# A change to a kernel

A Trainium2 kernel in Tile for eight cores. Each change is traced through the code before it is run; then its result is given, and at the end why.

## The inputs

From the reference program:

~~~python
kernel_name = 'mk_adaln_d1_jaxref_r4_e501ff'
_drawn_inputs = setup_float32
def setup_float32(seed: int=0):
    np.random.seed(seed)
    _w = jnp.asarray
    def _L0_attn_setup():
        import jax, jax.numpy as jnp
        import numpy as np
        N_HEAD = 16
        key = jax.random.key(0)
        k1, k2, k3 = jax.random.split(key, 3)
        B, T, C = (4, 512, 512)
        x = jax.random.normal(k1, (B, T, C), dtype=jnp.float32)
        W_attn = jax.random.normal(k2, (3 * C, C), dtype=jnp.float32) * 0.02
        W_proj = jax.random.normal(k3, (C, C), dtype=jnp.float32) * 0.02
        return {'x': x, 'W_attn': W_attn, 'W_proj': W_proj}
    _L0_attn_in = _L0_attn_setup()
    def _L0_ffn_setup():
        import jax, jax.numpy as jnp
        import numpy as np
        B, P = (32, 64)
        DIMS = [512, 1024, 1024, 512]
        key = jax.random.key(0)
        ks = jax.random.split(key, 7)
        def lin(k, fan_out, fan_in):
            s = 1.0 / np.sqrt(fan_in)
            return jax.random.uniform(k, (fan_out, fan_in), jnp.float32, -s, s)
        return {'classifier_input': jax.random.normal(ks[0], (B, P, DIMS[0]), jnp.float32), 'W1': lin(ks[1], DIMS[1], DIMS[0]), 'b1': jax.random.uniform(ks[2], (DIMS[1],), jnp.float32, -0.02, 0.02), 'W2': lin(ks[3], DIMS[2], DIMS[1]), 'b2': jax.random.uniform(ks[4], (DIMS[2],), jnp.float32, -0.02, 0.02), 'W3': lin(ks[5], DIMS[3], DIMS[2]), 'b3': jax.random.uniform(ks[6], (DIMS[3],), jnp.float32, -0.02, 0.02)}
    _L0_ffn_in = _L0_ffn_setup()
    _L0_c = _w((lambda *s: np.random.randn(*s).astype(np.float32) * 0.05)(8, 512))
    _L0_wmod = _w((lambda *s: np.random.randn(*s).astype(np.float32) * 0.05)(512, 6 * 512) * 512 ** (-0.5))
    _d = {'L0_attn_x': _L0_attn_in['x'], 'L0_attn_W_attn': _L0_attn_in['W_attn'], 'L0_attn_W_proj': _L0_attn_in['W_proj'], 'L0_ffn_W1': _L0_ffn_in['W1'], 'L0_ffn_b1': _L0_ffn_in['b1'], 'L0_ffn_W2': _L0_ffn_in['W2'], 'L0_ffn_b2': _L0_ffn_in['b2'], 'L0_ffn_W3': _L0_ffn_in['W3'], 'L0_ffn_b3': _L0_ffn_in['b3'], 'L0_c': _L0_c, 'L0_wmod': _L0_wmod}
    _x0 = _d['L0_attn_x']
    _d['L0_attn_x'] = jax.random.normal(jax.random.fold_in(jax.random.key(0), 1), (8, 512, 512), dtype=_x0.dtype)
    del _x0
    return _d
def setup_float32(seed=0):
    import zlib
    import numpy as np
    out = dict(_drawn_inputs(seed))
    spreads = {}
    factors = {'L0_attn_W_attn': 8.0,
     'L0_attn_W_proj': 8.0,
     'L0_ffn_W1': 10.56,
     'L0_ffn_b1': 64.0,
     'L0_ffn_b2': 64.0,
     'L0_ffn_b3': 63.723,
     'L0_ffn_W2': 2.973}
    for name, (base, spread) in spreads.items():
        noise = np.random.default_rng([zlib.crc32(name.encode()), seed]).standard_normal(out[name].shape)
        drawn = base * np.exp(spread * noise) if base else spread * noise
        out[name] = jnp.asarray(drawn.astype(out[name].dtype))
    for name, factor in factors.items():
        out[name] = (out[name] * factor).astype(out[name].dtype)
    return out
def setup_inputs():
    return {k: jnp.asarray(v).astype(jnp.bfloat16) for k, v in setup_float32(0).items()}
~~~

## The kernel

This version passes the check below.

~~~python
import concourse.bass as bass
import concourse.tile as tile
from concourse import mybir
from concourse.libnrt import PhysicalAddress, TRN2_NUM_CORES_PER_NODE
from concourse.replica_groups import (
    get_dma_mask_from_physical,
    logical_to_physical_core_id,
)
F32 = mybir.dt.float32
BF16 = mybir.dt.bfloat16
ALU = mybir.AluOpType
ACT = mybir.ActivationFunctionType
AX = mybir.AxisListType
ENG = mybir.EngineType
P = 128
BATCH = ("core_a", "core_b", "hbm")
NG = {0: 4, 1: 2, 2: 1, 3: 1}
SCALE = float(32.0 ** -0.5)
GAP = object()
def input_shard_spec():
    return {
        "L0_attn_x": (BATCH, None, None),
        "L0_c": (BATCH, None),
    }
def rank0_route(arm):
    node, rank = arm.pa.node_id, arm.logical % 8
    mine = arm.logical % TRN2_NUM_CORES_PER_NODE
    phys0 = logical_to_physical_core_id(mine - rank, node)
    me = logical_to_physical_core_id(mine, node)
    target = PhysicalAddress.from_phys(phys0, node_id=node)
    mask = get_dma_mask_from_physical(me, phys0)
    return rank, target.pnc, target.rid, mask
def kernel(tc, ins, outs):
    nc = tc.nc
    x = ins["L0_attn_x"][0]
    c = ins["L0_c"]
    wat, wpr = ins["L0_attn_W_attn"], ins["L0_attn_W_proj"]
    w1, w2, w3 = ins["L0_ffn_W1"], ins["L0_ffn_W2"], ins["L0_ffn_W3"]
    b1, b2, b3 = ins["L0_ffn_b1"], ins["L0_ffn_b2"], ins["L0_ffn_b3"]
    wmod = ins["L0_wmod"]
    out = outs[0]
    V, S, G, T = nc.vector, nc.scalar, nc.gpsimd, nc.tensor
    from contextlib import ExitStack
    with ExitStack() as ctx:
        cp = ctx.enter_context(tc.sbuf_pool(name="const", bufs=1))
        wk = ctx.enter_context(tc.sbuf_pool(name="work", bufs=2))
        ps = ctx.enter_context(tc.psum_pool(name="ps", bufs=5))
        pg = ctx.enter_context(tc.psum_pool(name="pg", bufs=3))
        S.preload_act_table_set("natural_log_exp_and_others")
        x_sb = cp.tile([P, 4, 512], BF16, name="x_sb")
        c_sb = cp.tile([P, 4], BF16, name="c_sb")
        S.dma_start(out=c_sb[:], in_=c[0, :].rearrange("(k p) -> p k", p=P))
        for i in range(4):
            nc.sync.dma_start(out=x_sb[:, i, :], in_=x[i * P:(i + 1) * P, :])
        wm = cp.tile([P, 4, 3072], BF16, name="wm")
        wmr = wmod.rearrange("(k p) j -> p k j", p=P)
        for j in (0, 512):
            nc.sync.dma_start(out=wm[:, :, j:j + 512], in_=wmr[:, :, j:j + 512])
        waT = cp.tile([P, 4, 1536], BF16, name="waT")
        wpT = cp.tile([P, 4, 512], BF16, name="wpT")
        w1T = cp.tile([P, 4, 1024], BF16, name="w1T")
        w2T = cp.tile([P, 8, 1024], BF16, name="w2T")
        w3T = cp.tile([P, 8, 512], BF16, name="w3T")
        for f0, f1 in ((0, 256), (512, 768), (1024, 1536), (256, 512), (768, 1024)):
            nc.sync.dma_start_transpose(out=waT[:, :, f0:f1], in_=wat[f0:f1, :])
        b_sb = cp.tile([20, P], BF16, name="b_sb")
        nc.sync.dma_start(out=b_sb[0:8, :], in_=b1.rearrange("(k p) -> k p", p=P))
        nc.sync.dma_start(out=b_sb[8:16, :], in_=b2.rearrange("(k p) -> k p", p=P))
        nc.sync.dma_start(out=b_sb[16:20, :], in_=b3.rearrange("(k p) -> k p", p=P))
        nc.sync.dma_start(out=wm[:, :, 1024:3072], in_=wmr[:, :, 1024:3072])
        nc.sync.dma_start_transpose(out=wpT[:], in_=wpr[:, :])
        for f in range(2):
            nc.sync.dma_start_transpose(
                out=w1T[:, :, f * 512:(f + 1) * 512], in_=w1[f * 512:(f + 1) * 512, :])
        for f in range(4):
            nc.sync.dma_start_transpose(
                out=w2T[:, :, f * 256:(f + 1) * 256], in_=w2[f * 256:(f + 1) * 256, :])
        for f in range(2):
            nc.sync.dma_start_transpose(
                out=w3T[:, :, f * 256:(f + 1) * 256], in_=w3[f * 256:(f + 1) * 256, :])
        ident = cp.tile([P, P], BF16, name="ident")
        G.memset(ident[:], 0.0)
        G.affine_select(out=ident[:], in_=ident[:], compare_op=ALU.not_equal, fill=1.0,
                        base=0, pattern=[[-1, P]], channel_multiplier=1)
        zero = cp.tile([P, 512], BF16, name="zero")
        V.memset(zero[:], 0.0)
        warm = ps.tile([P, 512], F32, name="warm", tag="s")
        for k in range(20):
            T.matmul(warm[:], lhsT=zero[:, 0:P], rhs=zero[:], start=True, stop=True)
        eps = cp.tile([P, 1], F32, name="eps")
        V.memset(eps[:], 1e-5)
        one = cp.tile([P, 1], F32, name="one")
        V.memset(one[:], 1.0)
        mhalf = cp.tile([P, 4], F32, name="mhalf")
        G.memset(mhalf[:], -0.5)
        ones = cp.tile([P, P], BF16, name="ones")
        V.memset(ones[:], 1.0)
        M = []
        for i in range(4):
            m = cp.tile([P, P], BF16, name=f"M{i}")
            V.memset(m[:], 0.0)
            M.append(m)
        ca = wk.tile([P, 4], F32, name="ca")
        S.activation(ca[:], c_sb[:], ACT.Abs)
        S.activation(ca[:], ca[:], ACT.Exp, scale=-1.0)
        S.activation(ca[:], ca[:], ACT.Ln, bias=one[:])
        th = wk.tile([P, 4], F32, name="th")
        V.scalar_tensor_tensor(out=th[:], in0=c_sb[:], scalar=0.0, in1=ca[:], op0=ALU.min, op1=ALU.subtract)
        S.activation(th[:], th[:], ACT.Exp)
        V.tensor_tensor(out=th[:], in0=th[:], in1=c_sb[:], op=ALU.mult)
        sc = cp.tile([P, 3, 4], BF16, name="sc")
        for q in range(3):
            V.tensor_copy(out=sc[:, q, :], in_=th[:])
            if q < 2:
                V.tensor_tensor(out=th[:], in0=th[:], in1=sc[:, q, :], op=ALU.subtract)
        md = cp.tile([P, 24], F32, name="md")
        def mod_cols(j0, j1):
            mp = pg.tile([P, j1 - j0, 3], F32, name="mp", tag="g")
            for j in range(j0, j1):
                for k in range(4):
                    T.matmul(mp[:, j - j0, :], lhsT=wm[:, k, j * P:(j + 1) * P],
                             rhs=sc[:, :, k], start=(k == 0), stop=(k == 3))
            V.tensor_reduce(out=md[:, j0:j1], in_=mp[:], axis=AX.X, op=ALU.add)
        def layernorm(src, dst, w):
            n = len(src)
            st = wk.tile([P, n, 6], F32, name="st" + w)
            mv = wk.tile([P, n, 2], F32, name="mv" + w)
            for k in range(n):
                V.bn_stats(out=st[:, k, :], in_=src[k])
                V.bn_aggr(out=mv[:, k, :], in_=st[:, k, :])
            rs = wk.tile([P, n], F32, name="rs" + w)
            S.activation(rs[:], mv[:, :, 1], ACT.Ln, bias=eps[:])
            S.activation(rs[:], rs[:], ACT.Exp, scale=-0.5)
            for k in range(n):
                V.tensor_scalar(out=dst[k], in0=src[k], scalar1=mv[:, k, 0:1], scalar2=rs[:, k:k + 1],
                                op0=ALU.subtract, op1=ALU.mult)
        xn = cp.tile([P, 4, 512], BF16, name="xn")
        for i in (0, 2):
            layernorm([x_sb[:, i, :], x_sb[:, i + 1, :]], [xn[:, i, :], xn[:, i + 1, :]], "1")
        mod_cols(0, 8)
        V.tensor_scalar(out=md[:, 4:8], in0=md[:, 4:8], scalar1=1.0, scalar2=None, op0=ALU.add)
        h1T = cp.tile([P, 4, 512], BF16, name="h1T")
        for ct in range(4):
            tp = ps.tile([P, 512], BF16, name="tp", tag="s")
            for i in range(4):
                T.transpose(tp[:, i * P:(i + 1) * P], xn[:, i, ct * P:(ct + 1) * P], ident[:])
            if ct % 2:
                S.activation(h1T[:, ct, :], tp[:], ACT.Identity, bias=md[:, ct:ct + 1], scale=md[:, 4 + ct:5 + ct])
            else:
                V.tensor_scalar(out=h1T[:, ct, :], in0=tp[:], scalar1=md[:, 4 + ct:5 + ct],
                                scalar2=md[:, ct:ct + 1], op0=ALU.mult, op1=ALU.add)
        maskn = cp.tile([P, P], BF16, name="maskn")
        G.memset(maskn[:], 0.0)
        G.affine_select(out=maskn[:], in_=maskn[:], compare_op=ALU.is_ge, fill=-1e30,
                        base=0, pattern=[[-1, P]], channel_multiplier=1)
        maskT = cp.tile([P, P], BF16, name="maskT")
        G.memset(maskT[:], 0.0)
        G.affine_select(out=maskT[:], in_=maskT[:], compare_op=ALU.is_ge, fill=-1e30,
                        base=0, pattern=[[1, P]], channel_multiplier=-1)
        sel4 = cp.tile([P, 4], BF16, name="sel4")
        G.memset(sel4[:], 0.0)
        for r in range(4):
            G.affine_select(out=sel4[:], in_=sel4[:], compare_op=ALU.not_equal, fill=-1.0,
                            base=-32 * r, pattern=[[-1, 4]], channel_multiplier=1)
        sel = cp.tile([P, 4, P], BF16, name="sel")
        G.tensor_copy(out=sel[:], in_=sel4[:, :, None].to_broadcast([P, 4, P]))
        QT = cp.tile([P, 4, 512], BF16, name="QT")
        KT = cp.tile([P, 4, 512], BF16, name="KT")
        vsb = cp.tile([P, 4, 512], BF16, name="vsb")
        def qk(g):
            for ft, dst in ((g, QT), (4 + g, KT)):
                qp = pg.tile([P, 512], F32, name="qp", tag="g")
                for ct in range(4):
                    T.matmul(qp[:], lhsT=waT[:, ct, ft * P:(ft + 1) * P], rhs=h1T[:, ct, :],
                             start=(ct == 0), stop=(ct == 3))
                    if ct < 3:
                        yield 0.27
                evac(dst[:, g, :], qp[:])
                yield 0.27
        def vproj(i):
            vp = pg.tile([P, 512], F32, name="vp", tag="g")
            for ct in range(4):
                T.matmul(vp[:], lhsT=h1T[:, ct, i * P:(i + 1) * P], rhs=waT[:, ct, 1024:1536],
                         start=(ct == 0), stop=(ct == 3))
                if ct < 3:
                    yield 0.27
            evac(vsb[:, i, :], vp[:])
            yield 0.27
        flip = [0]
        def evac(dst, src):
            flip[0] ^= 1
            if flip[0]:
                S.activation(dst, src, ACT.Copy)
            else:
                V.tensor_copy(out=dst, in_=src)
        gb_sb = cp.tile([P, 3, 512], BF16, name="gb_sb")
        wpS = cp.tile([P, 4, 512], BF16, name="wpS")
        w3S = cp.tile([P, 8, 512], BF16, name="w3S")
        w1S = cp.tile([P, 4, 1024], BF16, name="w1S")
        bT = cp.tile([P, 20], F32, name="bT")
        b1T = cp.tile([P, 8], F32, name="b1T")
        def fold_gates():
            bp = pg.tile([P, 20], BF16, name="bp", tag="g")
            T.transpose(bp[:], b_sb[:], ident[0:20, 0:20])
            V.tensor_copy(out=bT[:], in_=bp[:])
            yield 0.1
            for half in (0, 1):
                mp = pg.tile([P, 8, 3], F32, name="mp", tag="g")
                j0 = 8 + 8 * half
                for j in range(j0, j0 + 8):
                    for k in range(4):
                        T.matmul(mp[:, j - j0, :], lhsT=wm[:, k, j * P:(j + 1) * P],
                                 rhs=sc[:, :, k], start=(k == 0), stop=(k == 3))
                    if j % 4 == 3:
                        yield 0.5
                V.tensor_reduce(out=md[:, j0:j0 + 8], in_=mp[:], axis=AX.X, op=ALU.add)
            yield GAP
            V.tensor_scalar(out=md[:, 16:20], in0=md[:, 16:20], scalar1=1.0, scalar2=None, op0=ALU.add)
            gate = cp.tile([P, 12], F32, name="gate")
            md2 = md[:, 8:24].rearrange("p (a b) -> p a b", b=4)[:, 0:4:3, :]
            ab = wk.tile([P, 2, 4], F32, name="ab")
            sg = wk.tile([P, 2, 4], F32, name="sg")
            V.tensor_scalar(out=ab[:], in0=md2, scalar1=-1.0, scalar2=0.25, op0=ALU.mult, op1=ALU.max)
            V.tensor_scalar(out=sg[:], in0=md2, scalar1=0.0, scalar2=2.0, op0=ALU.is_ge, op1=ALU.mult)
            V.tensor_tensor(out=ab[:], in0=ab[:], in1=md2, op=ALU.max)
            V.scalar_tensor_tensor(out=gate[:, 0:8].rearrange("p (a b) -> p a b", b=4), in0=sg[:], scalar=-1.0,
                                   in1=ab[:], op0=ALU.add, op1=ALU.mult)
            V.tensor_tensor(out=gate[:, 8:12], in0=gate[:, 4:8], in1=bT[:, 16:20], op=ALU.mult)
            yield GAP
            dgs = []
            for q in range(3):
                for ct in range(4):
                    dg = wk.tile([P, P], BF16, name="dg", bufs=12)
                    V.tensor_scalar(out=dg[:], in0=ident[:], scalar1=gate[:, q * 4 + ct:q * 4 + ct + 1], scalar2=None, op0=ALU.mult)
                    dgs.append(dg)
                yield GAP
            for q in range(3):
                gp = pg.tile([P, 512], F32, name="gp", tag="g")
                for ct in range(4):
                    T.matmul(gp[:, ct * P:(ct + 1) * P], lhsT=ones[:], rhs=dgs[q * 4 + ct][:], start=True, stop=True)
                S.activation(gb_sb[:, q, :], gp[:], ACT.Copy)
                yield 0.27
                yield GAP
            for ct in range(4):
                V.tensor_tensor(out=wpS[:, ct, :], in0=wpT[:, ct, :], in1=gb_sb[:, 0, :], op=ALU.mult)
        def fold_w1():
            sbr = wk.tile([P, 4], BF16, name="sbr")
            V.tensor_copy(out=sbr[:], in_=md[:, 12:16])
            for k in range(2):
                yield GAP
            b1p = pg.tile([P, 8], F32, name="b1p", tag="g")
            for ft in range(8):
                for ct in range(4):
                    T.matmul(b1p[:, ft:ft + 1], lhsT=w1T[:, ct, ft * P:(ft + 1) * P], rhs=sbr[:, ct:ct + 1],
                             start=(ct == 0), stop=(ct == 3))
                if ft % 4 == 3:
                    yield 0.5
            V.tensor_tensor(out=b1T[:], in0=b1p[:], in1=bT[:, 0:8], op=ALU.add)
            for ct in range(4):
                yield GAP
                V.tensor_scalar(out=w1S[:, ct, :], in0=w1T[:, ct, :], scalar1=md[:, 16 + ct:17 + ct], scalar2=None, op0=ALU.mult)
            for hh in range(2):
                G.tensor_tensor(out=w3S[:, hh * 4:hh * 4 + 4, :], in0=w3T[:, hh * 4:hh * 4 + 4, :],
                                in1=gb_sb[:, 1:2, :].to_broadcast([P, 4, 512]), op=ALU.mult)
        aT = [cp.tile([P, 4, P], BF16, name=f"aT{i}") for i in range(4)]
        def att_scores(i, g0, rs):
            ng = NG[i]
            tiles = {r: ps.tile([P, ng, (i + 1) * P], F32, name="sq", tag="s") for r in rs}
            for r in rs:
                T.matmul(tiles[r][:, :, i * P:(i + 1) * P], lhsT=ident[:], rhs=maskn[:, None, :].to_broadcast([P, ng, P]),
                         start=True, stop=False, skip_group_check=True)
            for gi in range(ng):
                for r in rs:
                    pr = slice(32 * r, 32 * r + 32)
                    T.matmul(tiles[r][:, gi, :], lhsT=QT[pr, g0 + gi, i * P:(i + 1) * P],
                             rhs=KT[pr, g0 + gi, 0:(i + 1) * P], start=False, stop=(gi == ng - 1), skip_group_check=True)
            for r in rs:
                V.tensor_reduce(out=M[i][:, 32 * r + g0:32 * r + g0 + ng], in_=tiles[r][:], axis=AX.X, op=ALU.max)
        def att_max(i):
            mp = ps.tile([P, P], BF16, name="mtp", tag="s")
            T.transpose(mp[:], M[i][:], ident[:])
            mT = wk.tile([P, P], BF16, name="mT", bufs=3)
            V.tensor_copy(out=mT[:], in_=mp[:])
            return mT
        def att_probs(i, g0, mT):
            ng, n = NG[i], i + 1
            tiles = [ps.tile([P, ng, n, P], F32, name="sk", tag="s") for r in range(4)]
            for r in range(4):
                T.matmul(tiles[r][:, :, i, :], lhsT=ident[:], rhs=maskT[:, None, :].to_broadcast([P, ng, P]),
                         start=True, stop=False, skip_group_check=True)
            for gi in range(ng):
                for j in range(n):
                    for r in range(4):
                        pr = slice(32 * r, 32 * r + 32)
                        T.matmul(tiles[r][:, gi, j, :], lhsT=KT[pr, g0 + gi, j * P:(j + 1) * P],
                                 rhs=QT[pr, g0 + gi, i * P:(i + 1) * P],
                                 start=False, stop=False, skip_group_check=True)
            for gi in range(ng):
                for r in range(4):
                    pr = slice(32 * r, 32 * r + 32)
                    T.matmul(tiles[r][:, gi, :, :], lhsT=sel[pr, g0 + gi, :],
                             rhs=mT[pr, None, :].to_broadcast([32, n, P]),
                             start=False, stop=(gi == ng - 1), skip_group_check=True)
            PT = wk.tile([P, 4, ng, n, P], BF16, name="PT")
            for r in range(4):
                S.activation(PT[:, r], tiles[r][:], ACT.Exp, scale=SCALE)
            return PT
        def att_out(i, g0, PT):
            ng, n = NG[i], i + 1
            nsub = min(ng, 2)
            for s0 in range(0, ng, nsub):
                av = pg.tile([P, 2, nsub, P], F32, name="av", tag="g")
                for kind in (1, 0):
                    for gi in range(nsub):
                        for j in range(n):
                            for r in range(4):
                                h = (g0 + s0 + gi) * 4 + r
                                lhsT = ones[:, 0:32] if kind else vsb[:, j, h * 32:(h + 1) * 32]
                                T.matmul(av[32 * r:32 * r + 32, kind, gi, :], lhsT=lhsT,
                                         rhs=PT[:, r, s0 + gi, j, :], start=(j == 0), stop=(j == n - 1))
                rec = wk.tile([P, nsub, P], F32, name="rec")
                S.activation(rec[:], av[:, 1], ACT.Ln)
                S.activation(rec[:], rec[:], ACT.Exp, scale=-1.0)
                V.tensor_tensor(out=aT[i][:, g0 + s0:g0 + s0 + nsub, :], in0=av[:, 0], in1=rec[:], op=ALU.mult)
        res = cp.tile([P, 4, 512], BF16, name="res")
        land = cp.tile([P, 7, 4, 512], BF16, name="land")
        def tail(i):
            yp = pg.tile([P, 512], F32, name="yp", tag="g")
            for ct in range(4):
                T.matmul(yp[:], lhsT=aT[i][:, ct, :], rhs=wpS[:, ct, :], start=(ct == 0), stop=(ct == 3))
            x1 = wk.tile([P, 512], BF16, name="x1")
            V.tensor_tensor(out=x1[:], in0=yp[:], in1=x_sb[:, i, :], op=ALU.add)
            st = wk.tile([P, 6], F32, name="st2")
            V.bn_stats(out=st[:], in_=x1[:])
            mv = wk.tile([P, 2], F32, name="mv2")
            V.bn_aggr(out=mv[:], in_=st[:])
            ve = wk.tile([P, 1], F32, name="ve2")
            V.tensor_scalar(out=ve[:], in0=mv[:, 1:2], scalar1=1e-5, scalar2=None, op0=ALU.add)
            rs = wk.tile([P, 1], F32, name="rs2")
            G.tensor_tensor(out=rs[:], in0=ve[:], in1=mhalf[:, 0:1], op=ALU.pow)
            xb = cp.tile([P, 512], F32, name=f"x1b{i}")
            G.tensor_tensor(out=xb[:], in0=x1[:], in1=gb_sb[:, 2, :], op=ALU.add)
            yield 1.05
            yield GAP
            yield GAP
            xn2 = wk.tile([P, 512], BF16, name="xn2")
            V.tensor_scalar(out=xn2[:], in0=x1[:], scalar1=mv[:, 0:1], scalar2=rs[:], op0=ALU.subtract, op1=ALU.mult)
            tp2 = pg.tile([P, 4, P], BF16, name="tp2", tag="g")
            for ct in range(4):
                T.transpose(tp2[:, ct, :], xn2[:, ct * P:(ct + 1) * P], ident[:])
            h2 = wk.tile([P, 4, P], BF16, name="h2")
            S.activation(h2[:], tp2[:], ACT.Copy)
            yield 0.27
            yield GAP
            g1 = wk.tile([P, 8, P], BF16, name="g1")
            g2 = wk.tile([P, 8, P], BF16, name="g2")
            for w, nk, src, dst, bt, b0 in ((w1S, 4, h2, g1, b1T, 0), (w2T, 8, g1, g2, bT, 8)):
                for f0 in (0, 4):
                    fp = pg.tile([P, 4, P], F32, name="fp", tag="g")
                    for f in range(4):
                        for ct in range(nk):
                            T.matmul(fp[:, f, :], lhsT=w[:, ct, (f0 + f) * P:(f0 + f + 1) * P], rhs=src[:, ct, :],
                                     start=(ct == 0), stop=(ct == nk - 1))
                        if f < 3:
                            yield 0.07 * nk
                    for f in range(4):
                        d, sr = dst[:, f0 + f, :], fp[:, f, :]
                        bias = bt[:, b0 + f0 + f:b0 + f0 + f + 1]
                        if f0:
                            V.tensor_scalar(out=d, in0=sr, scalar1=bias, scalar2=0.0, op0=ALU.add, op1=ALU.max)
                        else:
                            S.activation(d, sr, ACT.Relu, bias=bias)
                    yield 0.07 * nk
                yield GAP
            op = pg.tile([P, 512], F32, name="op", tag="g")
            for ct in range(8):
                T.matmul(op[:], lhsT=g2[:, ct, :], rhs=w3S[:, ct, :], start=(ct == 0), stop=(ct == 7))
                if ct < 7:
                    yield 0.27
            V.tensor_tensor(out=res[:, i, :], in0=op[:], in1=xb[:], op=ALU.add)
            yield 0.27
        queue = []
        def fill(budget):
            while queue and budget > 0:
                c = next(queue[0], None)
                if c is None:
                    queue.pop(0)
                elif c is GAP:
                    return
                else:
                    budget -= c
        def run(gen):
            for _ in gen:
                pass
        steps = [(i, g0) for i in (3, 2, 1, 0) for g0 in range(0, 4, NG[i])]
        need = {g: qk(g) for g in (2, 3)}
        more = {0: [need[2], need[3], fold_gates(), fold_w1()]}
        with tc.manual_schedule(engines={ENG.PE, ENG.Activation, ENG.DVE}):
            run(qk(0))
            att_scores(*steps[0], (0, 1))
            att_scores(*steps[0], (2, 3))
            run(qk(1))
            for i in range(4):
                run(vproj(i))
            for n, st in enumerate(steps):
                nxt = steps[n + 1] if n + 1 < len(steps) else None
                queue.extend(more.get(n, []))
                mT = att_max(st[0])
                fill(0.3)
                PT = att_probs(*st, mT)
                fill(0.6)
                if nxt:
                    if nxt[0] == 3 and nxt[1] in need:
                        run(need[nxt[1]])
                    att_scores(*nxt, (0, 1))
                    fill(0.7)
                    att_scores(*nxt, (2, 3))
                fill(0.5)
                att_out(*st, PT)
                if st[1] + NG[st[0]] == 4:
                    queue.append(tail(st[0]))
                fill(0.5)
            live = list(queue)
            while live:
                for gen in list(live):
                    while True:
                        c = next(gen, None)
                        if c is None:
                            live.remove(gen)
                        if c is None or c is GAP:
                            break
        with tc.collective(replica_groups=[list(range(8))], shared_outs=[land[:]], sems=4) as cc:
            for arm in tc.SwitchCoreId([ENG.Pool, ENG.SP]):
                rank, pnc, rid, mask = rank0_route(arm)
                if rank:
                    for i in range(4):
                        cc.remote_dma(land[:, rank - 1, i, :], res[:, i, :], remote_sem=cc.sems[i],
                                      pid=pnc, routing_id=rid, dma_engine_mask=mask)
                else:
                    cc.wait_entry_barrier(synchronizes=[land[:]])
                    total = 0
                    for r in range(1, 8):
                        src = logical_to_physical_core_id((arm.logical % TRN2_NUM_CORES_PER_NODE) + r, arm.pa.node_id)
                        me = logical_to_physical_core_id(arm.logical % TRN2_NUM_CORES_PER_NODE, arm.pa.node_id)
                        total += get_dma_mask_from_physical(src, me).bit_count()
                    for i in range(4):
                        nc.sync.dma_start(out=out[0, i * P:(i + 1) * P, :], in_=res[:, i, :])
                    for i in range(4):
                        cc.wait_inc(cc.sems[i], total, acquire=[land[:, :, i, :]])
                        nc.sync.dma_start(
                            out=out[1:8, i * P:(i + 1) * P, :].rearrange("b p o -> p b o"), in_=land[:, :, i, :])
~~~

## The check

Each version is built for the chip and then run in the instruction-level simulator with its race detector on. The run must end, and the outputs must be finite and agree with the reference within bounds. A version can fail by a data race, a semaphore race, a deadlock, NaN or inf, wrong values, a read of memory that it has not written, or a refusal by the build. The simulator fills memory that was never written with NaN and refuses most reads of bytes that still belong to an earlier tile. Tile gives a tile its slot at its first write; tiles of one tag take their slots in the order in which the code first writes them, while other ready work may be reordered; a deadlock over slots is found when the kernel is built.

## Change 1, to the kernel above

~~~diff
--- before.py
+++ after.py
@@ -17,6 +17,7 @@
 NG = {0: 4, 1: 2, 2: 1, 3: 1}
 SCALE = float(32.0 ** -0.5)
 GAP = object()
+WARM = True
 def input_shard_spec():
     return {
         "L0_attn_x": (BATCH, None, None),
@@ -194,9 +195,6 @@
             else:
                 V.tensor_copy(out=dst, in_=src)
         gb_sb = cp.tile([P, 3, 512], BF16, name="gb_sb")
-        wpS = cp.tile([P, 4, 512], BF16, name="wpS")
-        w3S = cp.tile([P, 8, 512], BF16, name="w3S")
-        w1S = cp.tile([P, 4, 1024], BF16, name="w1S")
         bT = cp.tile([P, 20], F32, name="bT")
         b1T = cp.tile([P, 8], F32, name="b1T")
         def fold_gates():
@@ -242,7 +240,7 @@
                 yield 0.27
                 yield GAP
             for ct in range(4):
-                V.tensor_tensor(out=wpS[:, ct, :], in0=wpT[:, ct, :], in1=gb_sb[:, 0, :], op=ALU.mult)
+                V.tensor_tensor(out=wpT[:, ct, :], in0=wpT[:, ct, :], in1=gb_sb[:, 0, :], op=ALU.mult)
         def fold_w1():
             sbr = wk.tile([P, 4], BF16, name="sbr")
             V.tensor_copy(out=sbr[:], in_=md[:, 12:16])
@@ -258,9 +256,9 @@
             V.tensor_tensor(out=b1T[:], in0=b1p[:], in1=bT[:, 0:8], op=ALU.add)
             for ct in range(4):
                 yield GAP
-                V.tensor_scalar(out=w1S[:, ct, :], in0=w1T[:, ct, :], scalar1=md[:, 16 + ct:17 + ct], scalar2=None, op0=ALU.mult)
+                V.tensor_scalar(out=w1T[:, ct, :], in0=w1T[:, ct, :], scalar1=md[:, 16 + ct:17 + ct], scalar2=None, op0=ALU.mult)
             for hh in range(2):
-                G.tensor_tensor(out=w3S[:, hh * 4:hh * 4 + 4, :], in0=w3T[:, hh * 4:hh * 4 + 4, :],
+                G.tensor_tensor(out=w3T[:, hh * 4:hh * 4 + 4, :], in0=w3T[:, hh * 4:hh * 4 + 4, :],
                                 in1=gb_sb[:, 1:2, :].to_broadcast([P, 4, 512]), op=ALU.mult)
         aT = [cp.tile([P, 4, P], BF16, name=f"aT{i}") for i in range(4)]
         def att_scores(i, g0, rs):
@@ -269,25 +267,34 @@
             for r in rs:
                 T.matmul(tiles[r][:, :, i * P:(i + 1) * P], lhsT=ident[:], rhs=maskn[:, None, :].to_broadcast([P, ng, P]),
                          start=True, stop=False, skip_group_check=True)
-            for gi in range(ng):
+            def products():
+                for gi in range(ng):
+                    for r in rs:
+                        pr = slice(32 * r, 32 * r + 32)
+                        T.matmul(tiles[r][:, gi, :], lhsT=QT[pr, g0 + gi, i * P:(i + 1) * P],
+                                 rhs=KT[pr, g0 + gi, 0:(i + 1) * P], start=False, stop=(gi == ng - 1), skip_group_check=True)
+            def maxima():
                 for r in rs:
-                    pr = slice(32 * r, 32 * r + 32)
-                    T.matmul(tiles[r][:, gi, :], lhsT=QT[pr, g0 + gi, i * P:(i + 1) * P],
-                             rhs=KT[pr, g0 + gi, 0:(i + 1) * P], start=False, stop=(gi == ng - 1), skip_group_check=True)
-            for r in rs:
-                V.tensor_reduce(out=M[i][:, 32 * r + g0:32 * r + g0 + ng], in_=tiles[r][:], axis=AX.X, op=ALU.max)
+                    V.tensor_reduce(out=M[i][:, 32 * r + g0:32 * r + g0 + ng], in_=tiles[r][:], axis=AX.X, op=ALU.max)
+            return products, maxima
+        def scores_now(i, g0, rs):
+            for stage in att_scores(i, g0, rs):
+                stage()
         def att_max(i):
-            mp = ps.tile([P, P], BF16, name="mtp", tag="s")
+            mp = pg.tile([P, P], BF16, name="mtp", tag="g")
             T.transpose(mp[:], M[i][:], ident[:])
             mT = wk.tile([P, P], BF16, name="mT", bufs=3)
             V.tensor_copy(out=mT[:], in_=mp[:])
             return mT
-        def att_probs(i, g0, mT):
+        def att_probs(i, g0, mT, ahead=None):
             ng, n = NG[i], i + 1
             tiles = [ps.tile([P, ng, n, P], F32, name="sk", tag="s") for r in range(4)]
             for r in range(4):
                 T.matmul(tiles[r][:, :, i, :], lhsT=ident[:], rhs=maskT[:, None, :].to_broadcast([P, ng, P]),
                          start=True, stop=False, skip_group_check=True)
+            early = att_scores(*ahead) if ahead else ()
+            if early:
+                early[0]()
             for gi in range(ng):
                 for j in range(n):
                     for r in range(4):
@@ -304,10 +311,13 @@
             PT = wk.tile([P, 4, ng, n, P], BF16, name="PT")
             for r in range(4):
                 S.activation(PT[:, r], tiles[r][:], ACT.Exp, scale=SCALE)
+            if early:
+                early[1]()
             return PT
         def att_out(i, g0, PT):
             ng, n = NG[i], i + 1
             nsub = min(ng, 2)
+            last = []
             for s0 in range(0, ng, nsub):
                 av = pg.tile([P, 2, nsub, P], F32, name="av", tag="g")
                 for kind in (1, 0):
@@ -321,14 +331,19 @@
                 rec = wk.tile([P, nsub, P], F32, name="rec")
                 S.activation(rec[:], av[:, 1], ACT.Ln)
                 S.activation(rec[:], rec[:], ACT.Exp, scale=-1.0)
-                V.tensor_tensor(out=aT[i][:, g0 + s0:g0 + s0 + nsub, :], in0=av[:, 0], in1=rec[:], op=ALU.mult)
+                def mult(dst=aT[i][:, g0 + s0:g0 + s0 + nsub, :], av=av, rec=rec):
+                    V.tensor_tensor(out=dst, in0=av[:, 0], in1=rec[:], op=ALU.mult)
+                last.append(mult)
+                if len(last) > 1:
+                    last.pop(0)()
+            return last
         res = cp.tile([P, 4, 512], BF16, name="res")
         land = cp.tile([P, 7, 4, 512], BF16, name="land")
         def tail(i):
             yp = pg.tile([P, 512], F32, name="yp", tag="g")
             for ct in range(4):
-                T.matmul(yp[:], lhsT=aT[i][:, ct, :], rhs=wpS[:, ct, :], start=(ct == 0), stop=(ct == 3))
-            x1 = wk.tile([P, 512], BF16, name="x1")
+                T.matmul(yp[:], lhsT=aT[i][:, ct, :], rhs=wpT[:, ct, :], start=(ct == 0), stop=(ct == 3))
+            x1 = wk.tile([P, 512], BF16, name="x1", bufs=3)
             V.tensor_tensor(out=x1[:], in0=yp[:], in1=x_sb[:, i, :], op=ALU.add)
             st = wk.tile([P, 6], F32, name="st2")
             V.bn_stats(out=st[:], in_=x1[:])
@@ -343,18 +358,18 @@
             yield 1.05
             yield GAP
             yield GAP
-            xn2 = wk.tile([P, 512], BF16, name="xn2")
+            xn2 = wk.tile([P, 512], BF16, name="xn2", bufs=3)
             V.tensor_scalar(out=xn2[:], in0=x1[:], scalar1=mv[:, 0:1], scalar2=rs[:], op0=ALU.subtract, op1=ALU.mult)
             tp2 = pg.tile([P, 4, P], BF16, name="tp2", tag="g")
             for ct in range(4):
                 T.transpose(tp2[:, ct, :], xn2[:, ct * P:(ct + 1) * P], ident[:])
-            h2 = wk.tile([P, 4, P], BF16, name="h2")
+            h2 = wk.tile([P, 4, P], BF16, name="h2", bufs=3)
             S.activation(h2[:], tp2[:], ACT.Copy)
             yield 0.27
             yield GAP
-            g1 = wk.tile([P, 8, P], BF16, name="g1")
-            g2 = wk.tile([P, 8, P], BF16, name="g2")
-            for w, nk, src, dst, bt, b0 in ((w1S, 4, h2, g1, b1T, 0), (w2T, 8, g1, g2, bT, 8)):
+            g1 = wk.tile([P, 8, P], BF16, name="g1", bufs=3)
+            g2 = wk.tile([P, 8, P], BF16, name="g2", bufs=3)
+            for w, nk, src, dst, bt, b0 in ((w1T, 4, h2, g1, b1T, 0), (w2T, 8, g1, g2, bT, 8)):
                 for f0 in (0, 4):
                     fp = pg.tile([P, 4, P], F32, name="fp", tag="g")
                     for f in range(4):
@@ -374,52 +389,61 @@
                 yield GAP
             op = pg.tile([P, 512], F32, name="op", tag="g")
             for ct in range(8):
-                T.matmul(op[:], lhsT=g2[:, ct, :], rhs=w3S[:, ct, :], start=(ct == 0), stop=(ct == 7))
+                T.matmul(op[:], lhsT=g2[:, ct, :], rhs=w3T[:, ct, :], start=(ct == 0), stop=(ct == 7))
                 if ct < 7:
                     yield 0.27
             V.tensor_tensor(out=res[:, i, :], in0=op[:], in1=xb[:], op=ALU.add)
             yield 0.27
         queue = []
         def fill(budget):
-            while queue and budget > 0:
-                c = next(queue[0], None)
-                if c is None:
-                    queue.pop(0)
-                elif c is GAP:
-                    return
-                else:
+            for gen in list(queue):
+                while budget > 0:
+                    c = next(gen, None)
+                    if c is None:
+                        queue.remove(gen)
+                    if c is None or c is GAP:
+                        break
                     budget -= c
+            if budget > 0.2 and WARM:
+                wt = pg.tile([P, 512], F32, name="wt", tag="g")
+                for k in range(int(budget / 0.2)):
+                    T.matmul(wt[:], lhsT=zero[:, 0:P], rhs=zero[:], start=True, stop=True)
         def run(gen):
             for _ in gen:
                 pass
         steps = [(i, g0) for i in (3, 2, 1, 0) for g0 in range(0, 4, NG[i])]
         need = {g: qk(g) for g in (2, 3)}
-        more = {0: [need[2], need[3], fold_gates(), fold_w1()]}
+        vs = [vproj(i) for i in range(4)]
+        queue.extend(vs + [need[2], need[3], fold_gates(), fold_w1()])
         with tc.manual_schedule(engines={ENG.PE, ENG.Activation, ENG.DVE}):
             run(qk(0))
-            att_scores(*steps[0], (0, 1))
-            att_scores(*steps[0], (2, 3))
+            scores_now(*steps[0], range(4))
             run(qk(1))
-            for i in range(4):
-                run(vproj(i))
+            done = []
             for n, st in enumerate(steps):
                 nxt = steps[n + 1] if n + 1 < len(steps) else None
-                queue.extend(more.get(n, []))
+                if nxt and nxt[0] == 3 and nxt[1] in need:
+                    run(need[nxt[1]])
                 mT = att_max(st[0])
-                fill(0.3)
-                PT = att_probs(*st, mT)
+                for f in done:
+                    f()
+                PT = att_probs(*st, mT, (*nxt, (0,)) if nxt else None)
+                if n and st[1] == 0:
+                    queue.append(tail(steps[n - 1][0]))
                 fill(0.6)
                 if nxt:
-                    if nxt[0] == 3 and nxt[1] in need:
-                        run(need[nxt[1]])
-                    att_scores(*nxt, (0, 1))
-                    fill(0.7)
-                    att_scores(*nxt, (2, 3))
-                fill(0.5)
-                att_out(*st, PT)
-                if st[1] + NG[st[0]] == 4:
-                    queue.append(tail(st[0]))
-                fill(0.5)
+                    scores_now(*nxt, (1,))
+                    fill(0.5)
+                    scores_now(*nxt, (2, 3))
+                if n == 0:
+                    for gen in vs:
+                        run(gen)
+                done = att_out(*st, PT)
+                if nxt:
+                    fill(0.4)
+            for f in done:
+                f()
+            queue.append(tail(steps[-1][0]))
             live = list(queue)
             while live:
                 for gen in list(live):
~~~

### Trace

1. Hunks, in order.
- `WARM = True`: a module constant.
- `wpS`, `w3S`, `w1S` are dropped (28 KiB per partition less).
- Fold of `wpT` now in place, on DVE.
- Folds of `w1T` (DVE) and `w3T` (Pool) in place.
- `att_scores` writes its mask and returns `products` and `maxima`; `scores_now` runs both; `att_max` moves `mtp` from tag "s" (5 slots) to "g" (3 slots); `att_probs` takes `ahead`.
- `att_probs` calls the early maxima after the Exps.
- `att_out` defers its last multiply and returns it.
- `tail` reads `wpT`; `x1`, `xn2`, `h2`, `g1`, `g2` get `bufs=3`; `w1T` and `w3T` are read.
- `fill` passes on to later generators at a GAP and adds `wt` matmuls in tag "g"; all fillers are queued at the start; `tail` is appended after `att_probs`.

2. In-place operands. `V.tensor_tensor(out=wpT[:, ct, :], in0=wpT[:, ct, :], ...)` has identical input and output patterns, so each element is read before its own overwrite, even with two ports. The Trainium skill's SBUF-overlap warning, on the VectorE page, concerns partial overlap, and there is none here. `w3T` on Pool is SBUF only. `b1p` must read unscaled `w1T`; its matmuls stand before `w1T[:, ct, :]` is scaled in the same generator. That closes the operand question. In-place storage does add a condition: each `tail` matmul must be issued after the fold, or it uses raw weights.

3. Tag "s". `scores_now(*steps[0], range(4))` first-writes 4 `sq` tiles in 5 slots. All four maxima are issued before `att_max`. `att_probs` first-writes 4 `sk`, then one `sq` for `(0,)`: 5 slots, full. The Exps free the `sk` slots; `scores_now(*nxt, (1,))` and `(2, 3)` take three of them. By the next `att_max` all four `sq` are reduced. The Exps wait only on `sk` products, which need `mT`, copied earlier. No cycle. Each tile pads to a bank of its own, so early `start=True` writes clear no other group's bits.

4. `M[i]`. In the last score step of a block, `ahead` writes `M[i-1]`, another tile. Within a block it writes other columns `32*r + g0` after the current `mT` copy. `sel` picks only row `g0 + gi` of each 32, and the rest of `M` is zero or a finite maximum. This holds.

5. Does `QT`/`KT` exist for `ahead`? At n=0 the next step is (3,1), and `run(qk(1))` came before. At n=1 `run(need[2])` precedes `att_probs`; at n=2 `run(need[3])`. `vs` are run at n=0 before `att_out`. Running an already started generator finishes it, and `fill` later removes it on None. Written in time.

6. Now the order of the fillers under the new `fill`. There are three fills per step: 0.6, 0.5, 0.4. Queue: four `vproj`, `need[2]`, `need[3]`, `fold_gates`, `fold_w1`.
- n=0: 0.6 takes three yields of `vs[0]`; 0.5 takes two more; `run` completes all of `vs`; 0.4 takes two yields of `need[2]`.
- n=1: `need[2]` is run out. Fills of 0.6, 0.5, 0.4 take 3, 2, 2 yields of `need[3]`, seven of its eight.
- n=2: `need[3]` is run out. 0.6: `fold_gates` gives 0.1 and 0.5, ending the budget. 0.5: the second half of the first `mp`. 0.4: the reduce, then 0.5 of the second `mp`.
- n=3: 0.6: the last 0.5, leaving 0.1; then the reduce and the first GAP of `fold_gates`; `fold_w1` copies `sbr` and reaches its first GAP. 0.5: `fold_gates` computes `gate` and reaches GAP two; `fold_w1` GAP two; about two `wt` matmuls. 0.4: `dg` for q=0, GAP three; `fold_w1` spends 0.5 on `b1p`.

7. Tag "g" up to there. At most a deferred `av`, one open filler tile and `mtp` are live: for example at the start of n=3 `av`, the second `mp`, `mtp`. That is 3 of 3; the `mtp` copy frees one and `f()` frees `av`. No cycle so far.

8. Is `fold_w1` itself ahead of what it needs? It reads `md[:, 16 + ct]` after its third GAP; `fold_gates` is earlier in the list and adds the 1.0 right after its first. Its `gb_sb[:, 1:2, :]` read follows GAP six, in a fill where `fold_gates` has already reached GAP seven, past the q=1 copy. The two folds keep their relative order.

9. Step n=4, st=(2,0): `if n and st[1] == 0` appends `tail(3)`. Where are the folds? `fold_gates` stands at GAP three; it still owes two `dg` groups, three `gp` copies into `gb_sb`, then the `wpT` multiply. Does anything keep `tail(3)` back? Old `fill` returned at a GAP and worked only on `queue[0]`; that served as the ordering and is gone. fill(0.6): `fold_gates` does q=1 of `dg`, GAP four, budget 0.6. `fold_w1` finishes `b1p` for 0.5, budget about 0.1, adds `b1T`, and GAPs. Budget is still above zero, so `next(gen)` starts `tail(3)`.

10. What `tail(3)` issues there: `T.matmul(yp[:], ..., rhs=wpT[:, ct, :])` on the loaded, unscaled `wpT`, since the multiply is issued later. A tracked WAR then orders that multiply after the read, which keeps the wrong value. Then, before its first yield, `G.tensor_tensor(out=xb[:], in0=x1[:], in1=gb_sb[:, 2, :], op=ALU.add)`. The sole writer is `S.activation(gb_sb[:, q, :], gp[:], ACT.Copy)` with q=2, which comes after GAP seven of `fold_gates`. No `gb_sb` slice at all has been written. Dependencies follow the traced order, so the read is not made to wait for that later write.

11. Can a fractional budget avoid it? 0.6 - 0.5 leaves 0.09999..., positive. Were it zero, the fill of 0.5 would still meet GAPs in both folds and reach the tail, with four GAPs still ahead of the `wpT` fold. The failure does not hang on rounding.

12. Other places. The deferred `mult` binds `av` and `rec` by default arguments and runs before the next block's `tail`, so `aT[3]` is complete. Two suspended generators plus `av` and `mtp` could later press on the three "g" slots; this possibility is less definite than step 10. `bufs=3` adds a few KiB against 28 KiB removed.

13. Weighing. Two certain faults lie at one point: raw `wpT` gives wrong finite values, and `gb_sb[:, 2, :]` is read before any write, which the simulator holds as NaN. The unwritten read stops the run before any output can be compared, so it should come first; a build-time stop over slots is the nearest alternative. The forecast is a read of memory never written.

Verdict before the run: it reads memory that it has not written, or goes out of bounds (chance of passing: 3 in 100).

### Result

The version deadlocked.

~~~text
concourse.bass_interp.DeadlockException: Deadlock detected!
Tile mv2_1756 (needed by I-1757, InstBNStatsAggregate from kernel.py::351) is waiting for a slot of tag 'mv2' (without tag= or offset=, a tile's tag is its name) of pool 'work' (bufs=2); all of that tag's slots are held by mv2_1563, mv2_1739.
If the tiles on a line above must be live at the same time, raise bufs= for their tag or give some of them another tag.
Core 0, ins I-1759, InstTensorScalarPtr from kernel.py::353 deadlocked waiting for instruction I-1757, InstBNStatsAggregate from kernel.py::351 to complete in instruction I-1759
Core 0, ins I-1761, InstTensorTensor from kernel.py::355 deadlocked waiting for instruction I-1759, InstTensorScalarPtr from kernel.py::353 to complete in instruction I-1761
Core 0, ins I-1765, InstTensorScalarPtr from kernel.py::362 deadlocked waiting for instruction I-1759, InstTensorScalarPtr from kernel.py::353 to start in instruction I-1765
Core 0, ins I-1767, InstMatmult from kernel.py::365 deadlocked waiting for instruction I-1765, InstTensorScalarPtr from kernel.py::362 to complete in instruction I-1767
Core 0, ins I-1768, InstMatmult from kernel.py::365 deadlocked waiting for instruction I-1765, InstTensorScalarPtr from kernel.py::362 to complete in instruction I-1768
Core 0, ins I-1768, InstMatmult from kernel.py::365 deadlocked waiting for instruction I-1767, InstMatmult from kernel.py::365 to start in instruction I-1768
Core 0, ins I-1769, InstMatmult from kernel.py::365 deadlocked waiting for instruction I-1767, InstMatmult from kernel.py::365 to start in instruction I-1769
Core 0, ins I-1770, InstMatmult from kernels/kernel
~~~

## Trying a fix

The message says mv2_1756, needed by I-1757, waits while mv2_1563 and mv2_1739 hold both slots. Each `tail` keeps `mv` and `rs` until its `xn2` multiply, across two GAPs. The new `fill` and the final loop pass on at a GAP, so a third tail starts first, likely `tail(0)` behind `tail(2)` and `tail(1)`. I-1765, an `xn2` multiply, stands behind I-1759 in DVE order, hence the circle. `x1` through `g2` got `bufs=3`; `mv2` and `rs2` did not. The list is cut. Reordering the drain would give up the interleave, so both tags need three slots. Steps 9 to 11 hold as a second fault: before any tail is queued, both folds must be run out, in order, since in-place weights and `gb_sb` have no other guard.

~~~diff
--- before.py
+++ after.py
@@ -348,9 +348,9 @@
             st = wk.tile([P, 6], F32, name="st2")
             V.bn_stats(out=st[:], in_=x1[:])
-            mv = wk.tile([P, 2], F32, name="mv2")
+            mv = wk.tile([P, 2], F32, name="mv2", bufs=3)
             V.bn_aggr(out=mv[:], in_=st[:])
             ve = wk.tile([P, 1], F32, name="ve2")
             V.tensor_scalar(out=ve[:], in0=mv[:, 1:2], scalar1=1e-5, scalar2=None, op0=ALU.add)
-            rs = wk.tile([P, 1], F32, name="rs2")
+            rs = wk.tile([P, 1], F32, name="rs2", bufs=3)
             G.tensor_tensor(out=rs[:], in0=ve[:], in1=mhalf[:, 0:1], op=ALU.pow)
             xb = cp.tile([P, 512], F32, name=f"x1b{i}")
@@ -415,5 +415,6 @@
         need = {g: qk(g) for g in (2, 3)}
         vs = [vproj(i) for i in range(4)]
-        queue.extend(vs + [need[2], need[3], fold_gates(), fold_w1()])
+        folds = [fold_gates(), fold_w1()]
+        queue.extend(vs + [need[2], need[3]] + folds)
         with tc.manual_schedule(engines={ENG.PE, ENG.Activation, ENG.DVE}):
             run(qk(0))
@@ -430,4 +431,6 @@
                 PT = att_probs(*st, mT, (*nxt, (0,)) if nxt else None)
                 if n and st[1] == 0:
+                    for gen in folds:
+                        run(gen)
                     queue.append(tail(steps[n - 1][0]))
                 fill(0.6)
~~~

By the budgets, `tail(3)` ends in the fill of n=10, so at most three tails are live in the drain, and three slots suffice. At n=4 both folds end before `tail(3)` is queued. The new risk is tag "g": an open `b1p` leaves two slots for `gp`, each copied at once. Later the peak is one open filler tile, the deferred `av` and `mtp`, exactly three. The added bytes are few. A miscount there is the main danger. Chance of passing: 86 in 100.

The patched version passed the check.

The pass confirms that the patched version builds and agrees with the reference; it was not run on a chip. It does not show that either hunk suffices alone, nor test the second fault by itself. The try's "both tags need three slots" is too strong for `rs2`: its write is on Pool, and by the code no DVE instruction ahead of the releasing `xn2` multiply waits for the third one, so that write would only wait. `mv2` needed the third slot. The patch cures the slot fault and keeps the interleaved tails. It gives up spreading the rest of the folds over later fills, and `fold_w1` need only finish before `w1T` is read. `st2` and `ve2` stay at two slots, each read soon after its write.

## Why change 1 failed

A slot frees after its tile's last reader, and `tc.manual_schedule` keeps DVE in code order; both follow from the message and the code. A DVE read that would release a slot, placed behind the DVE write that needs the slot, therefore never comes. The kernel before the change drove only `queue[0]`, so during the steps no second tail opened before the first finished.

The build stops while the instructions are being ordered, so no program exists and nothing reaches a chip.

The trace in hindsight. Step 12 went wrong: "`bufs=3` adds a few KiB" weighs bytes only. It did not list which `tail` tags stayed at the pool's `bufs=2`: `st2`, `mv2`, `ve2`, `rs2`. Of these, `mv2` and `rs2` stay live across the GAPs.

Step 13 ranked a simulator read above a slot deadlock, though such a deadlock is found at the build, first.

Step 11's "four GAPs still ahead" is three after that fill. The "28 KiB" of steps 1 and 12 is 20 KiB per partition: 4 for `wpS`, 8 for `w3S` and 8 for `w1S`. Step 6's "three fills per step" does not hold at n=10, where `nxt` is None and only the fill of 0.6 runs.

The early start of `tail(3)` in steps 9 and 10 recounts correctly from the code, with `wpT` unscaled and `gb_sb[:, 2, :]` unwritten in traced order; no run showed its outcome. The patched version lacks it: `for gen in folds:` runs both folds out before `tail(3)` is queued.

To carry over. When a scheduler of generators begins to interleave them, count for each tag how many instances can lie between first write and last reader, through the final drain loop, and compare that with `bufs`. More instances than slots only make a write wait, unless the releasing read itself stands behind that write, through a fixed engine order or a dependency; then it is a deadlock.
